# A change to a kernel

A Trainium2 kernel in raw Bass. Each change is traced through the code before it is run; then its result is given, and at the end why.

## The inputs

The reference program's inputs, by name, type and shape:

~~~text
x: float32 [12500, 256]
src: int32 [200000]
dst: int32 [200000]
L0_gnn_W_self: float32 [256, 256]
L0_gnn_W_neigh: float32 [256, 256]
L0_ffn_W_fx: float32 [256, 512]
L0_ffn_b_fx: float32 [512]
L0_ffn_W_x: float32 [256, 512]
L0_ffn_b_x: float32 [512]
L0_ffn_W_slice: float32 [64, 64]
L0_ffn_b_slice: float32 [64]
L0_ffn_W_q: float32 [64, 64]
L0_ffn_W_k: float32 [64, 64]
L0_ffn_W_v: float32 [64, 64]
L0_ffn_W_out: float32 [512, 256]
L0_ffn_b_out: float32 [256]
L0_ffn_temperature: float32 [1, 8, 1, 1]
~~~

## The kernel

This version passes the check below. Parts that the changes do not touch are left out, as marked.

~~~python
from contextlib import ExitStack
import concourse.bass as bass
import numpy as np
from concourse import mybir
P = 128
N = 12500
D = 256
E = 200000
TOPK = 32
H = 8
DH = 64
G = 64
HG = H * G
TN = -(-N // P)
LAST = N - (TN - 1) * P
TE = -(-E // P)
CH = -(-TE // P)
FULL_E = E // P
# ... lines 19 to 55 stand in the diff
def build(nc, x, src, dst, w_self, w_neigh, w_fx, b_fx, w_x, b_x, w_slice, b_slice, w_q, w_k, w_v, w_out, b_out,
          temperature, out):
    f32, bf16, i32 = mybir.dt.float32, mybir.dt.bfloat16, mybir.dt.int32
    ALU, ACT, AX = mybir.AluOpType, mybir.ActivationFunctionType, mybir.AxisListType
    messages = nc.dram_tensor("messages", [TN * P, 3 * D], bf16, kind="Internal").ap()
    weights_t = nc.dram_tensor("weights_t", [TN, P, HG], f32, kind="Internal").ap()
    plan_dram = nc.dram_tensor("plan_dram", [TN + 1, 4], i32, kind="Internal").ap()
    whole = ExitStack()
    def keeper(stack):
        return (lambda name, shape, dt: stack.enter_context(nc.sbuf_tensor(name, shape, dt)),
                lambda name: stack.enter_context(nc.psum_tensor(name, [P, 512], f32)),
                lambda name: stack.enter_context(nc.semaphore(name)))
    sb, _, _ = keeper(whole)
    x_all = sb("x_all", [P, TN, D], f32)
    src_cols = sb("src_cols", [P, CH * P], f32)
# ... lines 71 to 78 stand in the diff
    b_logit = sb("b_logit", [P, HG], f32)
    token_sum = sb("token_sum", [P, 2, HG], f32)
    norm_sum = sb("norm_sum", [P, HG], f32)
    def x_tile(t):
        return x_all[:, bass.ds(t.i, 1), :].rearrange("p o d -> p (o d)")
    with ExitStack() as one:
        sb, pb, sem = keeper(one)
# ... lines 86 to 91 left out
        win_int = sb("win_int", [P, TN + 1], i32)
# ... lines 93 to 98 left out
        last_part = sb("last_part", [P, TN], f32)
        first_part = sb("first_part", [P, TN], f32)
# ... lines 101 to 106 stand in the diff
        wx_t = sb("wx_t", [P, 4, D], f32)
        ws_pair = sb("ws_pair", [P, P], f32)
        bx_cols = sb("bx_cols", [P, 4], f32)
        bx_wide = sb("bx_wide", [P, 4, P], f32)
# ... lines 111 to 146 stand in the diff
        def _(sp):
            sp.wait_ge(pads_set, 3)
            for rows, ints in ((dst, dst_int), (src, src_int)):
                sp.dma_start(ints[:, 0:FULL_CH, :],
                             rows[0:FULL_CH * P * P].rearrange("(c p n) -> p c n", p=P, n=P)).then_inc(edges_in, 16)
                sp.dma_start(ints[0:LEFT_CH, FULL_CH, :],
# ... lines 153 to 155 left out
            sp.dma_start(wx[:, :, :], w_x.rearrange("(c p) n -> p c n", p=P)).then_inc(weights_in, 16)
            sp.dma_start(ws_pair[0:G, 0:G], w_slice).then_inc(weights_in, 16)
            sp.dma_start(ws_pair[G:P, G:P], w_slice).then_inc(weights_in, 16)
            with nc.allow_non_contiguous_dma(reason="512 single values, once"):
                sp.dma_start(bx_cols[:, :], b_x.rearrange("(c p) -> p c", p=P)).then_inc(weights_in, 16)
            sp.dma_start(bs_row[:, :], b_slice.rearrange("(o n) -> o n", o=1).broadcast_to([P, G])).then_inc(weights_in, 16)
            sp.dma_start(temp[:, :], temperature.rearrange("a h b c -> a (h b c)").broadcast_to([P, H])).then_inc(weights_in, 16)
            sp.dma_start(w_both[:, :, 0:D], w_self.rearrange("(c p) n -> p c n", p=P)).then_inc(weights_in, 16)
            sp.dma_start(w_both[:, :, D:2 * D], w_neigh.rearrange("(c p) n -> p c n", p=P)).then_inc(weights_in, 16)
            for a in range(0, TN - 1, XCH):
# ... lines 166 to 182 stand in the diff
            nc.gpsimd.iota(edge_int[:, :], pattern=[[P, CH]], base=1, channel_multiplier=1).then_inc(tables_made, 1)
            nc.gpsimd.iota(node_int[:, :], pattern=[[1, P]], base=0, channel_multiplier=0).then_inc(tables_made, 1)
            pool.wait_ge(consts_made, 3)
            nc.gpsimd.affine_select(out=ident[:, :], in_=ident[:, :], compare_op=ALU.not_equal, fill=1.0, base=0,
                                    pattern=[[-1, P]], channel_multiplier=1).then_inc(tables_made, 1)
# ... lines 188 to 204 stand in the diff
            for n in range(8):
                full = n % 4 < 3
                cols_of = src_cols if n < 4 else dst_cols
                width = 4 * P if full else (CH - 12) * P
                act.wait_ge(prep_pe, n + 1)
# ... lines 210 to 254 stand in the diff
            nc.vector.memset(src_int[:, FULL_CH, :], 0).then_inc(pads_set, 1)
            nc.vector.memset(x_all[:, TN - 1, :], 0.0)
            nc.vector.memset(ws_pair[:, :], 0.0).then_inc(pads_set, 1)
            nc.vector.memset(ident[:, :], 0.0).then_inc(consts_made, 1)
            nc.vector.memset(earlier[:, :], 0.0).then_inc(consts_made, 1)
            nc.vector.memset(ones[:, :], 1.0).then_inc(consts_made, 1)
            nc.vector.memset(eps[:, :], EPS).then_inc(consts_made, 1)
# ... lines 262 to 268 stand in the diff
            nc.vector.tensor_copy(src_f, src_int[:, :, :]).then_inc(prep, 1)
# ... lines 270 to 273 left out
            nc.vector.tensor_scalar(tail_f[:, :], dst_f[:, FULL_CH, :], 0.0, FAR, ALU.is_lt, ALU.mult).then_inc(prep, 1)
            dve.wait_ge(prep, 5)
            nc.vector.tensor_tensor(tail_f[:, :], tail_f[:, :], dst_f[:, FULL_CH, :], ALU.add).then_inc(prep, 1)
# ... lines 277 to 279 left out
            shape = [P, TN, CH]
# ... lines 281 to 284 left out
            nc.vector.tensor_tensor(starts[:, :, :], per_edge_tile(dmin), per_node_tile(window, 1), ALU.is_lt).then_inc(prep, 1)
# ... lines 286 to 289 left out
            nc.vector.tensor_tensor(starts[:, :, :], needed[:, :, :], per_edge_tile(edge_no), ALU.mult).then_inc(prep, 1)
            dve.wait_ge(prep, 11)
            nc.vector.tensor_reduce(last_part[:, :], starts[:, :, :], AX.X, ALU.max).then_inc(prep, 1)
            nc.vector.tensor_scalar(edge_no[:, :], edge_no[:, :], -1.0, MAXE, ALU.mult, ALU.add).then_inc(prep, 1)
            dve.wait_ge(prep, 13)
            nc.vector.tensor_tensor(needed[:, :, :], needed[:, :, :], per_edge_tile(edge_no), ALU.mult).then_inc(prep, 1)
# ... lines 296 to 298 left out
            nc.vector.tensor_reduce(cols[0:TN, 0:2], ps_p[0][0:TN, 0:2 * P].rearrange("t (a p) -> t a p", a=2), AX.X,
                                    ALU.max).then_inc(prep, 1)
            dve.wait_ge(prep, 16)
            nc.vector.tensor_scalar(cols[0:TN, 2:3], cols[0:TN, 0:1], 1.0, None, ALU.min).then_inc(prep, 1)
            nc.vector.tensor_scalar(cols[0:TN, 3:4], cols[0:TN, 1:2], -1.0, MAXE - 1.0, ALU.mult, ALU.add).then_inc(prep, 1)
            dve.wait_ge(prep, 18)
            nc.vector.tensor_tensor(plan_f[0:TN, 0:1], cols[0:TN, 2:3], cols[0:TN, 3:4], ALU.mult).then_inc(prep, 1)
# ... lines 306 to 376 stand in the diff
                if it.back(-2).exists():
# ... lines 378 to 384 stand in the diff
            pe.wait_ge(prep, 2)
            for n in range(8):
                rows = src_f if n < 4 else dst_f
                chunks = range((n % 4) * 4, min((n % 4) * 4 + 4, CH))
                wait(pe, prep_act, n - 1)
                for c in chunks:
                    done = nc.tensor.transpose(ps_t[n % 2][:, (c % 4) * P:(c % 4 + 1) * P], rows[:, c, :], ident[:, :])
                done.then_inc(prep_pe, 1)
            pe.wait_ge(weights_in, 128)
            for n in range(2):
                for c in range(2):
                    for k in range(2):
                        at = (2 * c + k) * P
                        done = nc.tensor.transpose(ps_w[n][:, at:at + P], wx[:, k, (2 * n + c) * P:(2 * n + c + 1) * P],
                                                   ident[:, :])
                done.then_inc(prep_pe, 1)
# ... lines 401 to 407 stand in the diff
            for k in range(2):
                for n in range(4):
# ... lines 410 to 443 stand in the diff
        mv = sb("mv2", [P, 2], f32)
# ... lines 445 to 447 left out
        rstd = sb("rstd2", [P, 1], f32)
        xn = sb("xn2", [P, 4, D], f32)
        xn_t = sb("xn_t2", [P, 2, 2, P], f32)
        logits = sb("logits", [P, 2, HG], f32)
        peak = sb("peak", [P, H], f32)
        weights = sb("weights", [P, 2, HG], f32)
        total = sb("total", [P, 2, H], f32)
        turned = sb("turned", [P, 2, HG], f32)
        ps_sum = [pb("ps_sum0"), pb("ps_sum1")]
        ps_x, ps_l, ps_s = pb("ps_x"), pb("ps_l"), pb("ps_s")
# ... lines 458 to 464 stand in the diff
            sem("l_done"), sem("l_kept"), sem("l_step"), sem("l_ready"))
        rough_made = sem("rough_made")
        exp_done, w_step, w_ready, tokens_done, turned_kept, sums_kept = (
            sem("exp_done"), sem("w_step"), sem("w_ready"), sem("tokens_done"), sem("turned_kept"), sem("sums_kept"))
# ... lines 469 to 509 stand in the diff
                t = it.back(1)
                if t.exists():
# ... lines 512 to 514 left out
                    nc.scalar.activation(rough[:, 1:2], rough[:, 0:1], ACT.Exp, scale=-0.5).then_inc(rough_made, 1)
                t = it.back(2)
                if t.exists():
                    s = t.slot(2)
                    act.wait_ge(xt_done, t.i + 1)
                    wait(act, l_done, t.i - 1)
                    nc.scalar.copy(xn_t[:, s, :, :].rearrange("p a b -> p (a b)"), ps_x[:, 0:D]).then_inc(xt_kept, 1)
                t = it.back(4)
                if t.exists():
                    s = t.slot(2)
                    act.wait_ge(l_ready, t.i + 1)
                    wait(act, tokens_done, t.i - 1)
                    nc.scalar.activation(weights[:, s, :], logits[:, s, :], ACT.Exp).then_inc(exp_done, 1)
                t = it.back(5)
                if t.exists():
                    s = t.slot(2)
                    act.wait_ge(tokens_done, t.i + 1)
                    wait(act, stored[s], t.round(2) * 16)
                    nc.scalar.copy(turned[:, s, :], ps_s[:, :]).then_inc(turned_kept, 1)
                    act.wait_ge(turned_kept, t.i + 1)
# ... lines 535 to 541 stand in the diff
                act.wait_ge(s, 16 * (TN // 2))
        @block.vector
        def _(dve):
# ... lines 545 to 557 stand in the diff
                dve.wait_ge(summed, t.i + 1)
                nc.vector.tensor_scalar(rdeg[:, s, 0:1], ps_sum[s][:, D:D + 1], 1.0, None, ALU.max).then_inc(add_step, 1)
                dve.wait_ge(add_step, done + 1)
                nc.vector.reciprocal(rdeg[:, s, 1:2], rdeg[:, s, 0:1]).then_inc(add_step, 1)
                dve.wait_ge(add_step, done + 2)
                nc.vector.scalar_tensor_tensor(x_tile(t), ps_sum[s][:, 0:D], rdeg[:, s, 1:2], x_tile(t), ALU.mult,
                                               ALU.add).then_inc(mean_added, 1)
                dve.wait_ge(mean_added, t.i + 1)
                dve.nop(nofuse=True)
                nc.vector.bn_stats(stats[:, :], x_tile(t)).then_inc(add_step, 1)
                dve.wait_ge(add_step, done + 3)
                dve.nop(nofuse=True)
                nc.vector.bn_aggr(mv[:, :], stats[:, :]).then_inc(add_step, 1)
                dve.wait_ge(add_step, done + 4)
                nc.vector.tensor_scalar(spread[:, :], mv[:, 1:2], EPS, None, ALU.add).then_inc(add_step, 1)
# ... lines 573 to 585 left out
            def by_head(a):
# ... lines 587 to 599 left out
            def normalise(t):
# ... lines 601 to 604 left out
                nc.vector.reciprocal(total[:, 1, :], total[:, 0, :]).then_inc(w_step, 1)
                dve.wait_ge(w_step, done + 2)
                nc.vector.tensor_tensor(by_head(weights[:, s, :]), by_head(weights[:, s, :]), wide(total[:, 1, :]),
                                        ALU.mult).then_inc(w_ready, 1)
            def step(it):
# ... lines 610 to 618 left out
        def _(pe):
# ... lines 620 to 626 stand in the diff
                with pe.Fori(0, steps) as i:
# ... lines 628 to 641 stand in the diff
            def turn_x(t):
                pe.wait_ge(xn_ready, t.i + 1)
                wait(pe, xt_kept, t.i)
                for c in range(2):
                    done = nc.tensor.transpose(ps_x[:, c * P:(c + 1) * P], xn[:, t.slot(4), c * P:(c + 1) * P], ident[:, :])
                done.then_inc(xt_done, 1)
            def slice_logits(t):
                s = t.slot(2)
                pe.wait_ge(xt_kept, t.i + 1)
                wait(pe, l_kept, t.i)
                nc.tensor.matmul(ps_l[:, :], xn_t[:, s, 0, :], w_logit[:, 0, :], start=True, stop=False)
                nc.tensor.matmul(ps_l[:, :], xn_t[:, s, 1, :], w_logit[:, 1, :], start=False, stop=True).then_inc(l_done, 1)
            def tokens(t):
# ... lines 655 to 657 left out
                wait(pe, turned_kept, t.i)
# ... lines 659 to 661 left out
                nc.tensor.matmul(ps_norm[:, :], ones[0:rows, :], weights[0:rows, s, :], start=t.is_first(),
                                 stop=t.is_last(), skip_group_check=True)
                for c in range(4):
                    done = nc.tensor.transpose(ps_s[:, c * P:(c + 1) * P], weights[:, s, c * P:(c + 1) * P], ident[:, :])
                done.then_inc(tokens_done, 1)
            def step(it):
                for back, stage in ((0, sum_messages), (1, turn_x), (2, slice_logits), (4, tokens)):
# ... lines 669 to 679 stand in the diff
        bfx = sb("bfx", [1, HG], f32)
        wqkv = sb("wqkv", [DH, 3, DH], f32)
        wo = sb("wo", [DH, H, D], f32)
# ... lines 683 to 692 left out
        weights_in, dve_step, pe_step, act_step = sem("weights_in3"), sem("dve_step"), sem("pe_step"), sem("act_step")
        biased, product, added = sem("biased"), sem("product"), sem("added")
        turned_in = [sem(f"turned_in{j}") for j in range(4)]
# ... lines 696 to 713 left out
        def _(pool):
            pool.wait_ge(weights_in, 112)
            def bias(t):
# ... lines 717 to 719 left out
        def _(act):
# ... lines 721 to 725 left out
            def store(t):
                s = t.slot(4)
                act.wait_ge(added, t.i + 1)
                if t.is_last():
                    act.dma_start(out[(TN - 1) * P:N, :], result[0:LAST, s, :]).then_inc(out_done[s], 16)
                else:
                    act.dma_start(out[bass.ds(t.i * P, P), :], result[:, s, :]).then_inc(out_done[s], 16)
# ... lines 733 to 736 left out
        def _(dve):
            def by_head(a):
# ... lines 739 to 770 left out
            def add(t):
# ... lines 772 to 838 left out
~~~

## The check

Each version is built for the chip and then run in the instruction-level simulator with its race detector on. The run must end, and the outputs must be finite and agree with the reference within bounds. A version can fail by a data race, a semaphore race, a deadlock, NaN or inf, wrong values, a read of memory that it has not written, or a refusal by the build. The simulator fills memory that was never written with NaN and refuses most reads of bytes that still belong to an earlier tile.

## Change 1, to the kernel above

~~~diff
--- before.py
+++ after.py
@@ -19,37 +19,40 @@
 LEFT_E = E - FULL_E * P
 FULL_CH = FULL_E // P
 LEFT_CH = FULL_E - FULL_CH * P
-RING = 16
-AHEAD = 32
+TU = TN // 2
+RING = 8
+AHEAD = 16
 EPS = 1e-5
 TAKEN = -3.0e38
 FAR = float(1 << 20)
 MAXE = 4096.0
 XCH = 14
 class Tile:
-    def __init__(self, k, step, at):
-        self.k, self.step, self.at = k, step, at
+    def __init__(self, k, step, at, count):
+        self.k, self.step, self.at, self.count = k, step, at, count
         self.i = at if isinstance(k, int) else k * step + at
     def back(self, d):
-        return Tile(self.k, self.step, self.at - d)
+        return Tile(self.k, self.step, self.at - d, self.count)
+    def half(self, a):
+        return Tile(self.k, self.step * 2, self.at * 2 + a, self.count * 2)
     def exists(self):
-        return not isinstance(self.k, int) or 0 <= self.at < TN
+        return not isinstance(self.k, int) or 0 <= self.at < self.count
     def is_first(self):
         return isinstance(self.k, int) and self.at == 0
     def is_last(self):
-        return isinstance(self.k, int) and self.at == TN - 1
+        return isinstance(self.k, int) and self.at == self.count - 1
     def slot(self, m):
         return self.at % m
     def round(self, m):
         return self.at // m if isinstance(self.k, int) else self.k * (self.step // m) + self.at // m
-def sweep(eng, first, loop_from, loop_to, last, unroll, body):
+def sweep(eng, first, loop_from, loop_to, last, unroll, body, count=TN):
     for t in range(first, loop_from):
-        body(Tile(0, 0, t))
+        body(Tile(0, 0, t, count))
     with eng.Fori(0, (loop_to - loop_from) // unroll) as k:
         for u in range(unroll):
-            body(Tile(k, unroll, loop_from + u))
+            body(Tile(k, unroll, loop_from + u, count))
     for t in range(loop_to, last + 1):
-        body(Tile(0, 0, t))
+        body(Tile(0, 0, t, count))
 def wait(eng, sem, count):
     if not (isinstance(count, int) and count <= 0):
         eng.wait_ge(sem, count)
@@ -71,8 +74,7 @@
     dst_cols = sb("dst_cols", [P, CH * P], f32)
     plan = sb("plan", [1, (TN + 1) * 4], i32)
     window = sb("window", [P, TN + 1], f32)
-    minus_window = sb("minus_window", [P, TN + 1], f32)
-    node_row = sb("node_row", [P, P], bf16)
+    node_row = sb("node_row", [P, P], f32)
     ident = sb("ident", [P, P], f32)
     ones = sb("ones", [P, P], f32)
     w_logit = sb("w_logit", [P, 2, HG], f32)
@@ -101,6 +103,7 @@
         earlier = sb("earlier", [P, P], f32)
         plan_f = sb("plan_f", [P, 4], f32)
         cols = sb("cols", [P, 8], f32)
+        pairs_int = sb("pairs_int", [P, 1], i32)
         plan_i = sb("plan_i", [P, 4], i32)
         w_both = sb("w_both", [P, 2, 2 * D], f32)
         wx = sb("wx", [P, 2, HG], f32)
@@ -111,36 +114,38 @@
         bs_row = sb("bs_row", [P, G], f32)
         temp = sb("temp", [P, H], f32)
         rtemp = sb("rtemp", [P, H], f32)
-        stats = sb("stats", [P, 2, 6], f32)
-        mv = sb("mv", [P, 2, 2], f32)
         eps = sb("eps", [P, 1], f32)
-        std = sb("std", [P, 2], f32)
-        rstd = sb("rstd", [P, 2], f32)
-        shift = sb("shift", [P, 2], f32)
-        xn = sb("xn", [P, 2, D], f32)
-        xn_t = sb("xn_t", [P, 2, 2, P], f32)
-        neigh = sb("neigh", [P, 2, D], f32)
-        left = sb("left", [P, D], f32)
-        top8 = sb("top8", [P, 4, 8], f32)
-        sparse = sb("sparse", [P, 2, D], f32)
-        rest = sb("rest", [P, 2, D], f32)
-        parts = sb("parts", [P, 2, 3 * D], bf16)
+        stats = sb("stats", [P, 2, 2, 6], f32)
+        mv = sb("mv", [P, 2, 2, 2], f32)
+        std = sb("std", [P, 2, 2], f32)
+        rstd = sb("rstd", [P, 2, 2], f32)
+        shift = sb("shift", [P, 2, 2], f32)
+        xn = sb("xn", [P, 2, 2, D], f32)
+        xn_t = sb("xn_t", [P, 2, 4 * P], f32)
+        neigh = sb("neigh", [P, 2, 2, D], f32)
+        left = sb("left", [P, 2, 2, D], f32)
+        top8 = sb("top8", [P, 2, 4, 8], f32)
+        mask = sb("mask", [P, 2, D], f32)
+        sparse = sb("sparse", [P, 2, 2, D], f32)
+        rest = sb("rest", [P, 2, 2, D], f32)
+        parts = sb("parts", [P, 2, 2, 3 * D], bf16)
         ps_t = [pb("ps_t0"), pb("ps_t1")]
-        ps_h = [pb("ps_h0"), pb("ps_h1")]
+        ps_h = [one.enter_context(nc.psum_tensor(f"ps_h{n}", [P, 2, 512], f32)) for n in range(2)]
         ps_p = [pb("ps_p0"), pb("ps_p1")]
-        ps_w = [pb("ps_w0"), pb("ps_w1")]
+        ps_w = [ps_h[1][:, 0, :], ps_h[1][:, 1, :]]
         pads_set, edges_in, weights_in, x_in = sem("pads_set"), sem("edges_in"), sem("weights_in"), sem("x_in")
         tables_made, consts_made, prep, prep_pe, prep_act = (
             sem("tables_made"), sem("consts_made"), sem("prep"), sem("prep_pe"), sem("prep_act"))
         plan_out, plan_in = sem("plan_out"), sem("plan_in")
         stats_made, means_made, std_made, rstd_made, shift_made = (
             sem("stats_made"), sem("means_made"), sem("std_made"), sem("rstd_made"), sem("shift_made"))
-        xn_done, xt_done, xt_kept, h_done, neigh_kept, base_done, top_step, sparse_done = (
+        xn_done, xt_done, xt_kept, h_done, neigh_kept, base_kept, mask_done, sparse_done = (
             sem("xn_done"), sem("xt_done"), sem("xt_kept"), sem("h_done"), sem("neigh_kept"),
-            sem("base_done"), sem("top_step"), sem("sparse_done"))
+            sem("base_kept"), sem("mask_done"), sem("sparse_done"))
+        top_step = [sem("top_step0"), sem("top_step1")]
         part1, rest1, part2, part3 = sem("part1"), sem("rest1"), sem("part2"), sem("part3")
         stored = [sem("stored0"), sem("stored1")]
-        FIRST, LOOP, LOOP_END, END = -3, 3, TN - 3, TN
+        FIRST, LOOP, LOOP_END, END = -3, 3, TU - 4, TU
         TOPS = 8
         block = one.enter_context(nc.Block())
         @block.sync
@@ -166,17 +171,18 @@
                 b = min(a + XCH, TN - 1)
                 sp.dma_start(x_all[:, a:b, :], x[a * P:b * P, :].rearrange("(t p) d -> p t d", p=P)).then_inc(x_in, 16)
             sp.dma_start(x_all[0:LAST, TN - 1, :], x[(TN - 1) * P:N, :]).then_inc(x_in, 16)
-            sp.wait_ge(prep, 25)
+            sp.wait_ge(prep, 27)
             sp.dma_start(plan_dram, plan_i[0:TN + 1, :]).then_inc(plan_out, 16)
             sp.wait_ge(plan_out, 16)
             sp.dma_start(plan[:, :], plan_dram.rearrange("t f -> (t f)").rearrange("(o n) -> o n", o=1)).then_inc(plan_in, 16)
-            def store(t):
-                sp.wait_ge(part3, t.i + 1)
-                sp.dma_start(messages[bass.ds(t.i * P, P), :], parts[:, t.slot(2), :]).then_inc(stored[t.slot(2)], 16)
-            sweep(sp, 0, 0, TN, TN - 1, 2, store)
+            def store(u):
+                sp.wait_ge(part3, u.i + 1)
+                sp.dma_start(messages[bass.ds(u.i * (2 * P), 2 * P), :].rearrange("(a p) n -> p a n", a=2),
+                             parts[:, u.slot(2), :, :]).then_inc(stored[u.slot(2)], 16)
+            sweep(sp, 0, 0, TU - 1, TU - 1, 2, store, TU)
             sp.wait_ge(plan_in, 16)
-            for s in stored:
-                sp.wait_ge(s, 16 * (TN // 2))
+            for n, s in enumerate(stored):
+                sp.wait_ge(s, 16 * ((TU + 1 - n) // 2))
         @block.gpsimd
         def _(pool):
             nc.gpsimd.iota(win_int[:, :], pattern=[[P, TN + 1]], base=0, channel_multiplier=0).then_inc(tables_made, 1)
@@ -188,17 +194,23 @@
             nc.gpsimd.affine_select(out=earlier[:, :], in_=earlier[:, :], compare_op=ALU.is_ge, fill=1.0, base=0,
                                     pattern=[[-1, P]], channel_multiplier=1).then_inc(tables_made, 1)
             def split(it):
-                t = it.back(1)
-                if not t.exists():
+                u = it.back(1)
+                if not u.exists():
                     return
-                s = t.slot(2)
-                pool.wait_ge(part1, t.i + 1)
-                wait(pool, part3, t.i - 1)
-                nc.gpsimd.tensor_tensor(rest[:, s, :], sparse[:, s, :], parts[:, s, 0:D], ALU.subtract).then_inc(rest1, 1)
-                pool.wait_ge(part2, t.i + 1)
-                nc.gpsimd.tensor_tensor(parts[:, s, 2 * D:3 * D], rest[:, s, :], parts[:, s, D:2 * D],
+                s = u.slot(2)
+                pool.wait_ge(top_step[0], u.i * TOPS + TOPS)
+                pool.wait_ge(top_step[1], u.i * TOPS + TOPS)
+                wait(pool, sparse_done, u.i)
+                pool.nop(nofuse=True)
+                nc.gpsimd.tensor_scalar(mask[:, :, :], left[:, s, :, :], TAKEN, None, ALU.is_equal).then_inc(mask_done, 1)
+                pool.wait_ge(mask_done, u.i + 1)
+                nc.gpsimd.tensor_tensor(sparse[:, s, :, :], mask[:, :, :], neigh[:, s, :, :], ALU.mult).then_inc(sparse_done, 1)
+                pool.wait_ge(part1, u.i + 1)
+                nc.gpsimd.tensor_tensor(rest[:, s, :, :], sparse[:, s, :, :], parts[:, s, :, 0:D], ALU.subtract).then_inc(rest1, 1)
+                pool.wait_ge(part2, u.i + 1)
+                nc.gpsimd.tensor_tensor(parts[:, s, :, 2 * D:3 * D], rest[:, s, :, :], parts[:, s, :, D:2 * D],
                                         ALU.subtract).then_inc(part3, 1)
-            sweep(pool, FIRST, LOOP, LOOP_END, END, 2, split)
+            sweep(pool, FIRST, LOOP, LOOP_END, END, 2, split, TU)
         @block.scalar
         def _(act):
             nc.scalar.preload_act_table(ACT.Sqrt)
@@ -210,45 +222,48 @@
                 nc.scalar.copy(cols_of[:, (n % 4) * 4 * P:(n % 4) * 4 * P + width],
                                ps_t[n % 2][:, 0:width]).then_inc(prep_act, 1)
             act.wait_ge(prep_pe, 9)
-            nc.scalar.copy(wx_t[:, 0:2, :], ps_w[0][:, :].rearrange("p (a k) -> p a k", a=2)).then_inc(prep_act, 1)
+            nc.scalar.copy(wx_t[:, 0:2, :], ps_w[0].rearrange("p (a k) -> p a k", a=2)).then_inc(prep_act, 1)
             act.wait_ge(prep_pe, 10)
-            nc.scalar.copy(wx_t[:, 2:4, :], ps_w[1][:, :].rearrange("p (a k) -> p a k", a=2)).then_inc(prep_act, 1)
+            nc.scalar.copy(wx_t[:, 2:4, :], ps_w[1].rearrange("p (a k) -> p a k", a=2)).then_inc(prep_act, 1)
             act.wait_ge(consts_made, 4)
             def step(it):
-                t = it.back(-3)
-                if t.exists():
-                    s = t.slot(2)
-                    act.wait_ge(means_made, t.i + 1)
-                    wait(act, rstd_made, t.i - 1)
-                    nc.scalar.activation(std[:, s:s + 1], mv[:, s, 1:2], ACT.Sqrt, bias=eps[:, :]).then_inc(std_made, 1)
-                t = it.back(-2)
-                if t.exists():
-                    s = t.slot(2)
-                    act.wait_ge(shift_made, t.i + 1)
-                    wait(act, xt_done, t.i - 1)
-                    nc.scalar.activation(xn[:, s, :], x_tile(t), ACT.Identity, bias=shift[:, s:s + 1],
-                                         scale=rstd[:, s:s + 1]).then_inc(xn_done, 1)
-                    act.wait_ge(xt_done, t.i + 1)
-                    wait(act, h_done, t.i - 1)
-                    nc.scalar.copy(xn_t[:, s, :, :].rearrange("p a b -> p (a b)"), ps_t[s][:, 0:D]).then_inc(xt_kept, 1)
-                t = it.back(1)
-                if t.exists():
-                    s = t.slot(2)
-                    act.wait_ge(sparse_done, t.i + 1)
-                    wait(act, stored[s], t.round(2) * 16)
-                    nc.scalar.copy(parts[:, s, 0:D], sparse[:, s, :]).then_inc(part1, 1)
-                t = it.back(-1)
-                if t.exists():
-                    s = t.slot(2)
-                    act.wait_ge(h_done, t.i + 1)
-                    wait(act, sparse_done, t.i - 1)
-                    nc.scalar.copy(neigh[:, s, :], ps_h[s][:, D:2 * D]).then_inc(neigh_kept, 1)
-                t = it.back(1)
-                if t.exists():
-                    s = t.slot(2)
-                    act.wait_ge(rest1, t.i + 1)
-                    nc.scalar.copy(parts[:, s, D:2 * D], rest[:, s, :]).then_inc(part2, 1)
-            sweep(act, FIRST, LOOP, LOOP_END, END, 2, step)
+                u = it.back(-3)
+                if u.exists():
+                    s = u.slot(2)
+                    act.wait_ge(means_made, u.i + 1)
+                    wait(act, rstd_made, u.i - 1)
+                    nc.scalar.activation(std[:, s, :], mv[:, s, :, 1], ACT.Sqrt, bias=eps[:, :]).then_inc(std_made, 1)
+                u = it.back(-2)
+                if u.exists():
+                    s = u.slot(2)
+                    act.wait_ge(shift_made, u.i + 1)
+                    wait(act, xt_done, u.i - 1)
+                    for a in range(2):
+                        done = nc.scalar.activation(xn[:, s, a, :], x_tile(u.half(a)), ACT.Identity,
+                                                    bias=shift[:, s, a:a + 1], scale=rstd[:, s, a:a + 1])
+                    done.then_inc(xn_done, 1)
+                    act.wait_ge(xt_done, u.i + 1)
+                    wait(act, h_done, u.i - 1)
+                    nc.scalar.copy(xn_t[:, s, :], ps_t[s][:, :]).then_inc(xt_kept, 1)
+                u = it.back(1)
+                if u.exists():
+                    s = u.slot(2)
+                    act.wait_ge(sparse_done, u.i + 1)
+                    wait(act, stored[s], u.round(2) * 16)
+                    nc.scalar.copy(parts[:, s, :, 0:D], sparse[:, s, :, :]).then_inc(part1, 1)
+                u = it.back(-1)
+                if u.exists():
+                    s = u.slot(2)
+                    act.wait_ge(h_done, u.i + 1)
+                    wait(act, sparse_done, u.i - 1)
+                    nc.scalar.copy(neigh[:, s, :, :], ps_h[s][:, :, D:2 * D]).then_inc(neigh_kept, 1)
+                    nc.scalar.copy(x_all[:, bass.ds(u.i * 2, 2), :], ps_h[s][:, :, 0:D]).then_inc(base_kept, 1)
+                u = it.back(1)
+                if u.exists():
+                    s = u.slot(2)
+                    act.wait_ge(rest1, u.i + 1)
+                    nc.scalar.copy(parts[:, s, :, D:2 * D], rest[:, s, :, :]).then_inc(part2, 1)
+            sweep(act, FIRST, LOOP, LOOP_END, END, 2, step, TU)
         @block.vector
         def _(dve):
             nc.vector.memset(dst_int[:, FULL_CH, :], -1).then_inc(pads_set, 1)
@@ -262,7 +277,6 @@
             nc.vector.memset(plan_f[:, :], 1.0)
             dve.wait_ge(tables_made, 3)
             nc.vector.tensor_copy(window[:, :], win_int[:, :])
-            nc.vector.tensor_scalar(minus_window[:, :], win_int[:, :], -1.0, None, ALU.mult)
             nc.vector.tensor_copy(edge_no[:, :], edge_int[:, :])
             nc.vector.tensor_copy(node_row[:, :], node_int[:, :])
             dve.wait_ge(edges_in, 96)
@@ -306,71 +320,77 @@
             dve.wait_ge(prep, 19)
             nc.vector.tensor_tensor(cols[0:TN, 4:5], cols[0:TN, 0:1], plan_f[0:TN, 0:1], ALU.subtract).then_inc(prep, 1)
             dve.wait_ge(prep, 20)
-            nc.vector.tensor_scalar(plan_f[0:TN, 1:2], cols[0:TN, 4:5], 1.0, None, ALU.max).then_inc(prep, 1)
+            nc.vector.tensor_scalar(pairs_int[0:TN, :], cols[0:TN, 4:5], 1.0, 1.0, ALU.max, ALU.add).then_inc(prep, 1)
+            dve.wait_ge(prep, 21)
+            nc.vector.tensor_scalar(pairs_int[0:TN, :], pairs_int[0:TN, :], 1, None, ALU.arith_shift_right).then_inc(prep, 1)
+            dve.wait_ge(prep, 22)
+            nc.vector.tensor_copy(plan_f[0:TN, 1:2], pairs_int[0:TN, :]).then_inc(prep, 1)
             dve.wait_ge(prep_pe, 12)
             nc.vector.tensor_copy(plan_f[0:TN + 1, 2:3], ps_p[1][0:TN + 1, 0:1]).then_inc(prep, 1)
             nc.vector.tensor_scalar(plan_f[0:TN + 1, 3:4], ps_p[1][0:TN + 1, 0:1], -1.0, None,
                                     ALU.add).then_inc(prep, 1)
-            dve.wait_ge(prep, 23)
+            dve.wait_ge(prep, 25)
             nc.vector.tensor_copy(plan_i[0:TN + 1, :], plan_f[0:TN + 1, :]).then_inc(prep, 1)
-            dve.wait_ge(prep, 24)
+            dve.wait_ge(prep, 26)
             nc.vector.tensor_scalar(plan_i[0:TN + 1, 3:4], plan_i[0:TN + 1, 3:4], AHEAD.bit_length() - 1, None,
                                     ALU.arith_shift_right).then_inc(prep, 1)
             dve.wait_ge(weights_in, 128)
             nc.vector.tensor_scalar(temp[:, :], temp[:, :], 0.1, 5.0, ALU.max, ALU.min).then_inc(prep, 1)
             nc.vector.tensor_copy(bx_wide[:, :, :],
                                   bx_cols[:, :].rearrange("p (c o) -> p c o", o=1).broadcast_to([P, 4, P])).then_inc(prep, 1)
-            dve.wait_ge(prep, 27)
+            dve.wait_ge(prep, 29)
             nc.vector.reciprocal(rtemp[:, :], temp[:, :]).then_inc(prep, 1)
-            dve.wait_ge(prep, 28)
+            dve.wait_ge(prep, 30)
             by_head = rtemp[:, :].rearrange("p (h o) -> p h o", o=1).broadcast_to([P, H, G])
             for c in range(2):
                 dve.wait_ge(prep_pe, 13 + c)
                 nc.vector.tensor_tensor(w_logit[:, c, :].rearrange("p (h g) -> p h g", h=H),
-                                        ps_w[c][:, :].rearrange("p (h g) -> p h g", h=H), by_head,
+                                        ps_w[c].rearrange("p (h g) -> p h g", h=H), by_head,
                                         ALU.mult).then_inc(prep, 1)
             dve.wait_ge(prep_pe, 15)
             b_heads = b_logit[:, :].rearrange("p (h g) -> p h g", h=H)
             nc.vector.tensor_tensor(b_heads, ps_p[0][:, :].rearrange("p (h g) -> p h g", h=H),
                                     bs_row[:, :].rearrange("p (o g) -> p o g", o=1).broadcast_to([P, H, G]),
                                     ALU.add).then_inc(prep, 1)
-            dve.wait_ge(prep, 31)
+            dve.wait_ge(prep, 33)
             nc.vector.tensor_tensor(b_heads, b_heads, by_head, ALU.mult).then_inc(prep, 1)
             dve.wait_ge(x_in, 16 * (-(-(TN - 1) // XCH) + 1))
-            def means(t):
-                s = t.slot(2)
-                nc.vector.bn_stats(stats[:, s, :], x_tile(t)).then_inc(stats_made, 1)
-                dve.wait_ge(stats_made, t.i + 1)
-                wait(dve, std_made, t.i - 1)
+            def means(u):
+                s = u.slot(2)
+                for a in range(2):
+                    done = nc.vector.bn_stats(stats[:, s, a, :], x_tile(u.half(a)))
+                done.then_inc(stats_made, 1)
+                dve.wait_ge(stats_made, u.i + 1)
+                wait(dve, std_made, u.i - 1)
                 dve.nop(nofuse=True)
-                nc.vector.bn_aggr(mv[:, s, :], stats[:, s, :]).then_inc(means_made, 1)
-            def shifts(t):
-                s = t.slot(2)
-                dve.wait_ge(std_made, t.i + 1)
-                wait(dve, xn_done, t.i - 1)
-                nc.vector.reciprocal(rstd[:, s:s + 1], std[:, s:s + 1]).then_inc(rstd_made, 1)
-                dve.wait_ge(rstd_made, t.i + 1)
-                nc.vector.tensor_scalar(shift[:, s:s + 1], mv[:, s, 0:1], rstd[:, s:s + 1], -1.0, ALU.mult,
-                                        ALU.mult).then_inc(shift_made, 1)
-            def top(t):
-                s, done = t.slot(2), t.i * TOPS
-                dve.wait_ge(neigh_kept, t.i + 1)
-                nc.vector.tensor_tensor(x_tile(t), x_tile(t), ps_h[s][:, 0:D], ALU.add).then_inc(base_done, 1)
+                for a in range(2):
+                    done = nc.vector.bn_aggr(mv[:, s, a, :], stats[:, s, a, :])
+                done.then_inc(means_made, 1)
+            def shifts(u):
+                s = u.slot(2)
+                dve.wait_ge(std_made, u.i + 1)
+                wait(dve, xn_done, u.i - 1)
+                nc.vector.reciprocal(rstd[:, s, :], std[:, s, :]).then_inc(rstd_made, 1)
+                dve.wait_ge(rstd_made, u.i + 1)
+                nc.vector.scalar_tensor_tensor(shift[:, s, :], mv[:, s, :, 0], -1.0, rstd[:, s, :], ALU.mult,
+                                               ALU.mult).then_inc(shift_made, 1)
+            def top(u):
+                s, done = u.slot(2), dve.snap(u.i * TOPS) if not isinstance(u.i, int) else u.i * TOPS
+                dve.wait_ge(neigh_kept, u.i + 1)
+                wait(dve, mask_done, u.i - 1)
+                dve.nop(nofuse=True)
                 for r in range(TOPK // 8):
-                    seen = neigh[:, s, :] if r == 0 else left[:, :]
-                    if r == 0:
-                        wait(dve, sparse_done, t.i)
-                    else:
-                        dve.wait_ge(top_step, done + 2 * r)
-                    dve.nop(nofuse=True)
-                    nc.vector.max(top8[:, r, :], seen).then_inc(top_step, 1)
-                    dve.wait_ge(top_step, done + 2 * r + 1)
-                    dve.nop(nofuse=True)
-                    nc.vector.match_replace(left[:, :], top8[:, r, :], seen, TAKEN).then_inc(top_step, 1)
-                dve.wait_ge(top_step, done + TOPS)
-                wait(dve, rest1, t.i - 1)
-                nc.vector.scalar_tensor_tensor(sparse[:, s, :], left[:, :], TAKEN, neigh[:, s, :], ALU.is_equal,
-                                               ALU.mult).then_inc(sparse_done, 1)
+                    for a in range(2):
+                        seen = neigh[:, s, a, :] if r == 0 else left[:, s, a, :]
+                        if r > 0:
+                            dve.wait_ge(top_step[a], done + 2 * r)
+                            dve.nop(nofuse=True)
+                        nc.vector.max(top8[:, a, r, :], seen).then_inc(top_step[a], 1)
+                    for a in range(2):
+                        seen = neigh[:, s, a, :] if r == 0 else left[:, s, a, :]
+                        dve.wait_ge(top_step[a], done + 2 * r + 1)
+                        dve.nop(nofuse=True)
+                        nc.vector.match_replace(left[:, s, a, :], top8[:, a, r, :], seen, TAKEN).then_inc(top_step[a], 1)
             def step(it):
                 if it.back(-3).exists():
                     means(it.back(-3))
@@ -378,7 +398,7 @@
                     shifts(it.back(-2))
                 if it.exists():
                     top(it)
-            sweep(dve, FIRST, LOOP, LOOP_END, END, 2, step)
+            sweep(dve, FIRST, LOOP, LOOP_END, END, 2, step, TU)
         @block.tensor
         def _(pe):
             pe.wait_ge(tables_made, 5)
@@ -401,7 +421,7 @@
             pe.wait_ge(prep, 15)
             nc.tensor.transpose(ps_p[0][0:TN, 0:P], last_part[:, :], ident[:, :])
             nc.tensor.transpose(ps_p[0][0:TN, P:2 * P], first_part[:, :], ident[:, :]).then_inc(prep_pe, 1)
-            pe.wait_ge(prep, 21)
+            pe.wait_ge(prep, 23)
             nc.tensor.matmul(ps_p[1][0:TN + 1, 0:1], earlier[0:TN, 0:TN + 1], plan_f[0:TN, 1:2], start=True,
                              stop=True).then_inc(prep_pe, 1)
             pe.wait_ge(prep_act, 10)
@@ -410,34 +430,43 @@
                     done = nc.tensor.matmul(ps_w[k][:, n * P:(n + 1) * P], wx_t[:, n, k * P:(k + 1) * P], ws_pair[:, :],
                                             start=True, stop=True)
                 done.then_inc(prep_pe, 1)
-            pe.wait_ge(prep, 27)
+            pe.wait_ge(prep, 29)
             for n in range(4):
                 done = nc.tensor.matmul(ps_p[0][:, n * P:(n + 1) * P], bx_wide[:, n, :], ws_pair[:, :], start=True, stop=True)
             done.then_inc(prep_pe, 1)
             def step(it):
-                t = it.back(-2)
-                if t.exists():
-                    s = t.slot(2)
-                    pe.wait_ge(xn_done, t.i + 1)
-                    wait(pe, xt_kept, t.i - 1)
-                    if t.is_first():
+                u = it.back(-2)
+                if u.exists():
+                    s = u.slot(2)
+                    pe.wait_ge(xn_done, u.i + 1)
+                    wait(pe, xt_kept, u.i - 1)
+                    if u.is_first():
                         pe.wait_ge(prep_act, 8)
-                    nc.tensor.transpose(ps_t[s][:, 0:P], xn[:, s, 0:P], ident[:, :])
-                    nc.tensor.transpose(ps_t[s][:, P:D], xn[:, s, P:D], ident[:, :]).then_inc(xt_done, 1)
-                t = it.back(-1)
-                if t.exists():
-                    s = t.slot(2)
-                    pe.wait_ge(xt_kept, t.i + 1)
-                    wait(pe, neigh_kept, t.i - 1)
-                    wait(pe, base_done, t.i - 1)
-                    nc.tensor.matmul(ps_h[s][:, :], xn_t[:, s, 0, :], w_both[:, 0, :], start=True, stop=False)
-                    nc.tensor.matmul(ps_h[s][:, :], xn_t[:, s, 1, :], w_both[:, 1, :], start=False, stop=True).then_inc(h_done, 1)
-            sweep(pe, FIRST, LOOP, LOOP_END, END, 2, step)
+                    for a in range(2):
+                        for c in range(2):
+                            at = (2 * a + c) * P
+                            done = nc.tensor.transpose(ps_t[s][:, at:at + P], xn[:, s, a, c * P:(c + 1) * P], ident[:, :])
+                    done.then_inc(xt_done, 1)
+                u = it.back(-1)
+                if u.exists():
+                    s = u.slot(2)
+                    pe.wait_ge(xt_kept, u.i + 1)
+                    wait(pe, base_kept, u.i - 1)
+                    if u.is_first():
+                        pe.wait_ge(prep, 32)
+                    for a in range(2):
+                        for c in range(2):
+                            at = (2 * a + c) * P
+                            nc.tensor.matmul(ps_h[s][:, a, :], xn_t[:, s, at:at + P], w_both[:, c, :], start=(c == 0), stop=False)
+                        done = nc.tensor.matmul(ps_h[s][:, a, 0:D], ident[:, :], x_tile(u.half(a)), start=False, stop=True)
+                    done.then_inc(h_done, 1)
+            sweep(pe, FIRST, LOOP, LOOP_END, END, 2, step, TU)
     with ExitStack() as two:
         sb, pb, sem = keeper(two)
-        index = sb("index", [P, AHEAD], i32)
-        onehot = sb("onehot", [P, AHEAD, P], bf16)
-        gathered = sb("gathered", [P, RING, 3 * D + 2], bf16)
+        index = sb("index", [P, 2 * AHEAD], i32)
+        nodes = sb("nodes", [P, 2, P], f32)
+        onehot = sb("onehot", [P, 2 * AHEAD, P], bf16)
+        gathered = sb("gathered", [P, 2 * RING, 3 * D + 2], bf16)
         zeros = sb("zeros", [P, D + 1], bf16)
         rdeg = sb("rdeg", [P, 2, 2], f32)
         stats = sb("stats2", [P, 6], f32)
@@ -458,7 +487,8 @@
         ps_tok = [pb("ps_tok0"), pb("ps_tok1")]
         ps_norm = pb("ps_norm")
         consts_made = sem("consts_made2")
-        landed = [sem(f"landed{j}") for j in range(RING)]
+        landed = [sem(f"landed{j}") for j in range(2 * RING)]
+        nodes_made = sem("nodes_made")
         index_ready, onehot_ready, messages_in, used = sem("index_ready"), sem("onehot_ready"), sem("messages_in"), sem("used")
         summed, add_step, mean_added, xn_ready, xt_done, xt_kept, l_done, l_kept, l_step, l_ready = (
             sem("summed"), sem("add_step"), sem("mean_added"), sem("xn_ready"), sem("xt_done2"), sem("xt_kept2"),
@@ -469,41 +499,45 @@
         stored = [sem("w_stored0"), sem("w_stored1")]
         ADDS, WAYS = 8, 2
         LOOP, LOOP_END, END = 7, TN - 3, TN + 4
-        STEPS_MAX = TE * TN
+        PAIRS = (TE + 1) // 2
+        PAIRS_MAX = PAIRS * TN
         def planned(eng, t, field, most):
             at = bass.ds(t.i * 4 + field, 1) if isinstance(t, Tile) else slice(t * 4 + field, t * 4 + field + 1)
             return eng.value_load(plan[0:1, at], min_val=0, max_val=most)
-        def edge_column(first, i):
-            return bass.ds(nc.s_assert_within(first + i, 0, TE - 1,
-                                              skip_runtime_bounds_check_because="the plan names edge tiles that exist"), 1)
+        def edge_columns(first, i):
+            return bass.ds(nc.s_assert_within(first + i * 2, 0, TE - 1,
+                                              skip_runtime_bounds_check_because="the plan names edge tiles that exist"), 2)
         block = two.enter_context(nc.Block())
         @block.sync
         def _(sp):
-            rounds = planned(sp, TN, 3, STEPS_MAX) + 1
+            rounds = planned(sp, TN, 3, PAIRS_MAX) + 1
             with sp.Fori(0, rounds) as k:
                 for j in range(AHEAD):
-                    sp.wait_ge(landed[j % RING], k * (16 * AHEAD // RING) + 16 * (j // RING + 1))
+                    for n in range(2):
+                        sp.wait_ge(landed[2 * (j % RING) + n], k * (16 * AHEAD // RING) + 16 * (j // RING + 1))
                     sp.sem_inc(messages_in, 1)
         @block.gpsimd
         def _(pool):
-            rounds = planned(pool, TN, 3, STEPS_MAX) + 1
+            rounds = planned(pool, TN, 3, PAIRS_MAX) + 1
             with pool.Fori(0, rounds) as k:
                 for j in range(AHEAD):
                     pool.wait_ge(index_ready, k * AHEAD + (j + 1))
                     pool.wait_ge(used, k * AHEAD + (j + 1 + AHEAD - RING))
                     pool.nop(nofuse=True)
-                    nc.gpsimd.indirect_dma_start(
-                        gathered[:, j % RING, 0:3 * D], None, messages,
-                        bass.IndirectOffsetOnAxis(ap=index[:, j:j + 1], axis=0)).then_inc(landed[j % RING], 16)
+                    for n in range(2):
+                        at, slot = 2 * j + n, 2 * (j % RING) + n
+                        nc.gpsimd.indirect_dma_start(
+                            gathered[:, slot, 0:3 * D], None, messages,
+                            bass.IndirectOffsetOnAxis(ap=index[:, at:at + 1], axis=0)).then_inc(landed[slot], 16)
         @block.scalar
         def _(act):
             nc.scalar.preload_act_table_set("natural_log_exp_and_others")
             def indices(t):
-                first, steps, before = (planned(act, t, f, m) for f, m in ((0, TE - 1), (1, TE), (2, STEPS_MAX)))
+                first, steps, before = (planned(act, t, f, m) for f, m in ((0, TE - 1), (1, PAIRS), (2, PAIRS_MAX)))
                 with act.Fori(0, steps) as i:
                     s = act.snap(before + i)
                     act.wait_ge(used, s + 1)
-                    nc.scalar.copy(index[:, bass.ds(s % AHEAD, 1)], src_cols[:, edge_column(first, i)]).then_inc(index_ready, 1)
+                    nc.scalar.copy(index[:, bass.ds(s % AHEAD * 2, 2)], src_cols[:, edge_columns(first, i)]).then_inc(index_ready, 1)
             def step(it):
                 if it.exists():
                     indices(it)
@@ -535,7 +569,7 @@
                     act.dma_start(weights_t[bass.ds(t.i, 1), :, :].rearrange("o p n -> p (o n)"),
                                   turned[:, s, :]).then_inc(stored[s], 16)
             sweep(act, 0, LOOP, LOOP_END, END, 4, step)
-            steps = planned(act, TN, 2, STEPS_MAX)
+            steps = planned(act, TN, 2, PAIRS_MAX)
             act.wait_ge(index_ready, steps)
             act.nop(nofuse=True).then_inc(index_ready, AHEAD)
             for s in stored:
@@ -545,13 +579,17 @@
             nc.vector.memset(zeros[:, :], 0.0).then_inc(consts_made, 1)
             nc.vector.memset(gathered[:, :, 3 * D:3 * D + 1], 1.0).then_inc(consts_made, 1)
             def onehots(t):
-                first, steps, before = (planned(dve, t, f, m) for f, m in ((0, TE - 1), (1, TE), (2, STEPS_MAX)))
+                first, steps, before = (planned(dve, t, f, m) for f, m in ((0, TE - 1), (1, PAIRS), (2, PAIRS_MAX)))
+                shape = [P, 2, P]
+                nc.vector.tensor_scalar(nodes[:, t.slot(2), :], node_row[:, :], window[:, bass.ds(t.i, 1)], None,
+                                        ALU.add).then_inc(nodes_made, 1)
+                dve.wait_ge(nodes_made, t.i + 1)
                 with dve.Fori(0, steps) as i:
                     s = dve.snap(before + i)
                     dve.wait_ge(used, s + 1)
-                    nc.vector.tensor_scalar(
-                        onehot[:, bass.ds(s % AHEAD, 1), :].rearrange("p o n -> p (o n)"), node_row[:, :],
-                        dst_cols[:, edge_column(first, i)], minus_window[:, bass.ds(t.i, 1)], ALU.subtract,
+                    nc.vector.tensor_tensor(
+                        onehot[:, bass.ds(s % AHEAD * 2, 2), :], nodes[:, t.slot(2):t.slot(2) + 1, :].broadcast_to(shape),
+                        dst_cols[:, edge_columns(first, i)].rearrange("p (e o) -> p e o", o=1).broadcast_to(shape),
                         ALU.is_equal).then_inc(onehot_ready, 1)
             def add_mean(t):
                 s, done = t.slot(2), t.i * ADDS
@@ -620,7 +658,7 @@
             pe.wait_ge(consts_made, 2)
             pe.nop(nofuse=True).then_inc(used, AHEAD)
             def sum_messages(t):
-                steps, before = planned(pe, t, 1, TE), planned(pe, t, 2, STEPS_MAX)
+                steps, before = planned(pe, t, 1, PAIRS), planned(pe, t, 2, PAIRS_MAX)
                 acc = ps_sum[t.slot(2)]
                 wait(pe, mean_added, t.i - 1)
                 nc.tensor.matmul(acc[:, 0:D + 1], zeros[:, 0:P], zeros[:, :], start=True, stop=False, skip_group_check=True)
@@ -628,14 +666,16 @@
                     s = pe.snap(before + i)
                     pe.wait_ge(onehot_ready, s + 1)
                     pe.wait_ge(messages_in, s + 1)
-                    hot = onehot[:, bass.ds(pe.snap(s % AHEAD), 1), :].rearrange("p o n -> p (o n)")
-                    slot = bass.ds(pe.snap(s % RING), 1)
-                    for part in range(3):
-                        width = D + (part == 2)
-                        done = nc.tensor.matmul(
-                            acc[:, 0:width], hot,
-                            gathered[:, slot, part * D:part * D + width].rearrange("p o n -> p (o n)"),
-                            start=False, stop=False, skip_group_check=True)
+                    first = pe.snap(s % AHEAD * 2)
+                    slot = pe.snap(s % RING * 2)
+                    for n in range(2):
+                        hot = onehot[:, bass.ds(first + n, 1), :].rearrange("p o n -> p (o n)")
+                        for part in range(3):
+                            width = D + (part == 2)
+                            done = nc.tensor.matmul(
+                                acc[:, 0:width], hot,
+                                gathered[:, bass.ds(slot + n, 1), part * D:part * D + width].rearrange("p o n -> p (o n)"),
+                                start=False, stop=False, skip_group_check=True)
                     done.then_inc(used, 1)
                 nc.tensor.matmul(acc[:, 0:D + 1], zeros[:, 0:P], zeros[:, :], start=False, stop=True,
                                  skip_group_check=True).then_inc(summed, 1)
@@ -669,11 +709,10 @@
                     if it.back(back).exists():
                         stage(it.back(back))
             sweep(pe, 0, LOOP, LOOP_END, END, 4, step)
-            steps = planned(pe, TN, 2, STEPS_MAX)
+            steps = planned(pe, TN, 2, PAIRS_MAX)
             pe.wait_ge(used, steps + AHEAD)
+            pe.wait_ge(messages_in, planned(pe, TN, 3, PAIRS_MAX) * AHEAD + (AHEAD - RING))
             pe.nop(nofuse=True).then_inc(used, RING)
-            pe.wait_ge(messages_in, planned(pe, TN, 3, STEPS_MAX) * AHEAD + (AHEAD - RING))
-            pe.nop(nofuse=True).then_inc(used, AHEAD - RING)
     with ExitStack() as three:
         sb, pb, sem = keeper(three)
         wfx = sb("wfx", [P, 2, HG], f32)
~~~

### Trace

1. Hunks in order.
- Constants: `RING` 8, `AHEAD` 16, `TU = TN // 2`. `Tile` gains `count` and `half`, and `sweep` gains `count`.
- Whole-kernel buffers: `minus_window` goes, `node_row` becomes f32.
- Phase one buffers: two node tiles per slot; new `mask`, `pairs_int`; `ps_h` is two 2-bank tensors, `ps_w` views `ps_h[1]`; new `base_kept`, `mask_done`, two `top_step`.
- SP: one store per 256 rows. Pool: mask and sparse added. ACT: 512-wide copies, and the base goes back to `x_all`. DVE: plan counts in pairs, `top` interleaves two halves. PE: x is added by an identity matmul.
- Phase two: index, one-hot and gathered slots are pairs; new `nodes`, `nodes_made`; 16 `landed`; the tail increments change.

2. Geometry. TN = 98, LAST = 84, TE = 1563, CH = 13, TU = 49. `LOOP_END` = 45, and (45 - 3) / 2 = 21 trips. In the last trip k = 20, back(-3) has i = 46 and 47; step 45 supplies 48, and step 46 fails `exists` because `count` is 49. Step 49 does back(1) = 48. `half` gives i = 4k + 2·at + a = 2·u.i + a. All 98 tiles are visited once.

3. Store sweep. 24 trips cover units 0 to 47, then unit 48 is static. It writes rows 12288 to 12543, and `messages` has 98·128 = 12544. Final waits are 16·25 for slot 0 and 16·24 for slot 1. Unit 0 skips its wait on `stored`, unit 2 waits for 16, and a middle unit i waits for 16·(i // 2). The counts match.

4. `prep` renumbering. The value after the subtract is 20; pairs give 21, 22 and the copy 23; the two `plan_f` columns 24, 25; `plan_i` 26; the shift 27; `temp` 28; `bx_wide` 29; `rtemp` 30; `w_logit` 31, 32; the bias 33, 34. SP waits for 27, PE for 23 before reading column 1, and for 29 before `bx_wide`. Each wait covers its producer. The pair count is (max(c, 1) + 1) >> 1: c = 1 gives 1, c = 2 gives 1, c = 3 gives 2.

5. PSUM. `ps_t` takes 2 banks, `ps_h` 4 and `ps_p` 2, so eight. Can PE overwrite `ps_w` inside `ps_h[1]` while DVE still reads it? Unit 0 executes `pe.wait_ge(prep, 32)`, the count after the second `w_logit` read. ACT's earlier reads are behind `prep_act` 10. The alias is closed.

6. The matmul group in each `ps_h` half. c = 0 starts over 512 columns, c = 1 adds, then `ident` times x adds to columns 0:256 with `start=False`. The PSUM page says bits set by the first matmul make later ones accumulate, so the value is xn·W_self + x. The halves are different banks, each one 2 KiB. The stop names only 256 of the 512 columns; the page gives `last_mm` no effect on the chip. Whether a check objects is not shown, which leaves some risk.

7. Are x and `ps_h` reused safely? ACT writes `x_all` after `h_done >= u+1`, which follows PE's read of x and, through `xn_done` and `shift_made`, DVE's `bn_stats`. PE rewrites slot s after `base_kept >= u-1`, the later of ACT's two reads in queue order. ACT's copy across two banks is allowed by the advanced-details page.

8. Statistics. `mv[:, s, :, 1]` is [P, 2] with step 2, `std` and `rstd` are [P, 2]. The shift is (mean·-1)·rstd, as before. Only the second `bn_stats` increments; the PSUM page calls the VectorE queue strict FIFO, and its increment comes on completion after the first. For `stats[s]` at u, the previous step's `shifts(u-2)` waited for `std_made >= u-1`, which follows the `bn_aggr` read.

9. `top`. Each half gets 2 increments per round over 4 rounds, so 8 = `TOPS`. At u = 0, r = 1 the max waits for 2, the replace for 3; r = 3 waits for 6, then 7. For u = 5 the base is 40. The split waits for both counters at 48. `left[s]` is rewritten only after `mask_done >= u-1`, meaning u-2's mask has read it. `top8` is single, yet each read of round r is followed by a wait before the next unit writes that round.

10. Pool lost `wait(pool, part3, t.i - 1)`. Can `rest[s]` or `parts[s]` now be overwritten early? ACT's part1 of u waits on `stored[s]` for u-2, whose store waited for part3 of u-2, and Pool writes `rest` after `part1 >= u+1`. The chain replaces the wait. `mask` is guarded by `sparse_done >= u`. Each Pool reader of Pool output has a semaphore between, as the GPSIMD page asks across cores. `sparse[s]` was read by ACT before part1 of u-2, which Pool awaited.

11. Deadlock in phase one. At step u, ACT part1(u-1) needs Pool's sparse(u-1), which needs top(u-1) from DVE's previous step. ACT neigh(u+1) needs PE h(u+1) and sparse(u-1), both free of part2. PE h(u+1) needs `base_kept` up to u-1, from ACT step u-2. No cycle appears.

12. Pairs of edge tiles. Columns first+2i and the next go up to 1563 at worst, inside 1664 columns. Does the extra tile add wrong edges? It lies beyond the last needed tile, so no destination matches; pad destinations are -1. An empty window reads tiles 0 and 1, neither matching. The line that closes it is `ALU.is_equal` against `nodes`.

13. `nodes`. DVE writes slot t % 2 and waits for `nodes_made >= t+1`. t-2's reads precede t-1's write in the same queue, and that write was awaited. The broadcasts are [P, 2, 128] on both inputs, in SBUF. Node numbers are exact in f32, which is why `node_row` had to leave bf16.

14. Ring. Pool's s needs `used >= s+9`; `used` starts at 16, so s-8 is consumed before its pair slot is overwritten. The index pair waits for `used >= s+1`, so s-16 is consumed. SP waits k·32 + 16·(j // 8 + 1) on both landed counters: k = 0, j = 0 wants 16, j = 8 wants 32, k = 1, j = 0 wants 48. One gather per counter is in flight at a time.

15. Tail, with T pairs and R = ceil(T / 16). Try T = 17, R = 2. `used` reaches 33, allowing s up to 24. PE waits for `messages_in >= 24`, which needs s = 23: reachable. Then `used` is 41, and s = 31 needs 40: reachable. Gathers 24 to 31 overwrite 16 to 23, either consumed or landed. With T = 32 the same waits hold. PE's `used` count and SP's last round both end.

16. Space. The largest growth in phase one is about 18 KiB per partition; phase two grows about 1 KiB. `src_int` and `dst_int` are allocated on lines left out, so the total cannot be formed and stays a risk.

17. No fault was found. The riskiest new access is the overwriting of `ps_h[1]`, which `ps_w` shares, closed by `pe.wait_ge(prep, 32)`. What remains is the partial stop of the group and the unseen space total. The forecast is a pass.

Verdict before the run: it passes the check (chance of passing: 77 in 100).

### Result

The version passed the check.

## Why change 1 passed

A near version failed with a data race:

~~~text
RaceCondition: Single-core race (core 0)
WRITE(gathered) without proper synchronization with prior op WRITE(gathered) that updates landed14 to 1712, but this WRITE only waited on landed14 >= 1696. Both are SDMA packets (numbered per (queue, engine) ring, over the whole run, in the order their producers registered them): prior is packets on SWDGE queue 0 (qPoolDynamic) engines 0,1,2,3,4,5,6,7,8,9,10,11,12,13,14,15 (#1710 on engine 0); current is packets on SWDGE queue 0 (qPoolDynamic) engines 0,1,2,3,4,5,6,7,8,9,10,11,12,13,14,15 (#1726 on engine 0): same ring (engine 0), but no packet from #1710 up to (not including) #1726 carries DM [cut]
[cut]
~~~

From that version to this one:

~~~diff
--- before.py
+++ after.py
@@ -712,7 +712,6 @@
             steps = planned(pe, TN, 2, PAIRS_MAX)
             pe.wait_ge(used, steps + AHEAD)
+            pe.wait_ge(messages_in, planned(pe, TN, 3, PAIRS_MAX) * AHEAD + (AHEAD - RING))
             pe.nop(nofuse=True).then_inc(used, RING)
-            pe.wait_ge(messages_in, planned(pe, TN, 3, PAIRS_MAX) * AHEAD + (AHEAD - RING))
-            pe.nop(nofuse=True).then_inc(used, AHEAD - RING)
     with ExitStack() as three:
         sb, pb, sem = keeper(three)
~~~

The easiest place to break is the tail. Pool gathers whole rounds of 16 pairs, so pairs past the last consumed one are protected only by what PE waits for before each release of `used` at the tail.

The message fits that. `landed14` is j % 8 = 7, n = 0. Since 1712 / 16 = 107, the prior write is pair 7 + 8·106 = 855 = 53·16 + 7. The packet numbers agree: with two gathers per pair, #1710 is 2·855 and #1726 is 2·863. The current one is therefore pair 863, which needs `used >= 872`. With T pairs in all, `used` is T + 16 after PE's last matmul. The near version then ran `pe.nop(nofuse=True).then_inc(used, RING)` at once. For T from 849 to 855 that admits pair 863 while pair 855 has neither been consumed nor awaited.

In the passing version `pe.wait_ge(messages_in, planned(pe, TN, 3, PAIRS_MAX) * AHEAD + (AHEAD - RING))` precedes the release. With field 3 = 53 it asks for 856. SP gives that increment only after `landed[14]` reaches 53·32 + 16 = 1712. The target is reachable, because pair 855 needs `used >= 864`, and T + 16 is at least 865.

The rule comes from the message and from the Trainium skill's DMA page: two DMAs that write the same bytes are not ordered by queue or engine, but by the full completion count.

On a chip. No chip run of this version is shown, and a pass in the simulator leaves that open.

The trace in hindsight. The forecast was right. Step 15 decided it: for T = 17, `used` is 33 and admits pair 24, over consumed pair 16. Pair 25 must wait until `messages_in` reaches 24, by which time pairs 17 to 23 have landed. Pair 31 needs 40 and 41 is given. Its R = ceil(T / 16) agrees with field 3, (T - 1) >> 4, plus 1. One reason in step 13 is false: `node_row` did not have to leave bf16. It holds only 0 to 127, which bf16 represents exactly, and the sums with `window` are written to `nodes`, which is f32. The verdict does not rest on it.

The result settles the two doubts left open: the check accepts the closing matmul on 256 of 512 columns (step 6), and the space suffices (step 16, growth about 18 KiB, total resting on left-out lines).

To carry over. When a gather ring runs past the last consumed entry, check that each tail release of ring slots comes after a wait for the landing of the unconsumed gathers it lets be overwritten, and that this landing count is reachable before the release.
